# A change to a kernel

A Trainium2 kernel in Tile for eight cores. Each change is traced through the code before it is run; then its result is given, and at the end why.

## The inputs

From the reference program:

~~~python
kernel_name = 'mk_xattn_ffn_d1_seqx_r2_817f7c'
~~~

The reference program's inputs, by name, type and shape, before any split over the cores:

~~~text
x: bfloat16 [4, 1024, 512]
ctx_1024: bfloat16 [4, 1024, 512]
L0_ffn_W_r: bfloat16 [512, 512]
L0_ffn_W_k: bfloat16 [512, 512]
L0_ffn_W_v: bfloat16 [512, 512]
L0_ffn_mu_r: bfloat16 [512]
L0_ffn_mu_k: bfloat16 [512]
~~~

## The kernel

This version passes the check below.

~~~python
import numpy as np
import ml_dtypes
from contextlib import ExitStack
import concourse.bass as bass
from concourse import mybir
F32 = mybir.dt.float32
BF = mybir.dt.bfloat16
I32 = mybir.dt.int32
A = mybir.AluOpType
AF = mybir.ActivationFunctionType
BIG = 1.0e30
LANES, W, LAG = 32, 32, 2
S = (1024 + LAG * (LANES - 1)) // 2
CH = 32
NCH = (S + CH - 1) // CH
PADR = 64
RT = 5
SL = (PADR + RT * 128) * W
EPS = 1e-5
NT = NCH * CH + 1
GR = 8
TLAG = 18
NE = 644
NC = 69
def input_shard_spec():
    return {
        "x": (("core_a", "core_b"), None, None),
        "ctx_1024": (("core_a", "core_b"), None, None),
    }
def dap(t, off, dims):
    a = t[:].flatten() if len(t.shape) > 1 else t[:]
    return bass.AP(a.tensor, a.offset + off, [list(q) for q in dims])
def start_table():
    tab = np.zeros((2, NC), np.int32)
    for e in range(NC):
        if e < 32:
            f, b = (0, e), (0, 0, 31 - e)
        elif e < 64:
            f, b = (0, e - 32), (0, 0, max(30 - (e - 32), 0))
        else:
            di, db = [(1, 0), (0, 1), (2, 0), (1, 1), (0, 2)][e - 64]
            f, b = (di, 31), (1, db, 31)
        tab[0, e] = (S - 1 - f[0]) * 1024 + f[1]
        loc = 31 - b[0]
        tab[1, e] = (S - 1 - b[1] - LAG * loc) * 1024 + b[2] + W * loc
    return tab
def kernel(tc, ins, outs):
    nc = tc.nc
    x, ctx = ins["x"], ins["ctx_1024"]
    wr, wk, wv = ins["L0_ffn_W_r"], ins["L0_ffn_W_k"], ins["L0_ffn_W_v"]
    mur, muk = ins["L0_ffn_mu_r"], ins["L0_ffn_mu_k"]
    out = outs[0]
    DVE = nc.vector
    eye = np.eye(128, dtype=np.float32)
    tab_perm = nc.inline_tensor(np.stack([eye, eye[:, ::-1]]).astype(ml_dtypes.bfloat16), name="tab_perm")
    tab_jf = nc.inline_tensor(np.ascontiguousarray(eye[:, ::-1]), name="tab_jf")
    tab_dir = nc.inline_tensor(np.stack([np.zeros((128, 1)), np.ones((128, 1))]).astype(np.float32), name="tab_dir")
    tab_col = nc.inline_tensor(np.broadcast_to(np.arange(513, dtype=np.float32), (128, 513)).copy(), name="tab_col")
    tab_row = nc.inline_tensor((639.0 - 2048.0 - np.arange(NE, dtype=np.float32)).reshape(1, NE), name="tab_row")
    tab_pos = nc.inline_tensor(np.broadcast_to(1.0 + 4.0 * np.arange(NT, dtype=np.float32), (LANES, NT)).copy(), name="tab_pos")
    tab_start = nc.inline_tensor(start_table(), name="tab_start")
    edge = np.zeros((LANES, 1), np.float32)
    edge[LANES - 1] = BIG
    tab_edge = nc.inline_tensor(edge, name="tab_edge")
    pid = nc.partition_id()
    d = pid % 2
    with ExitStack() as st:
        cp = st.enter_context(tc.sbuf_pool(name="const", bufs=1))
        dp = st.enter_context(tc.tile_pool(name="dram", bufs=1, space=bass.MemoryType.DRAM))
        ps = st.enter_context(tc.psum_pool(name="ps", bufs=2))
        pst = st.enter_context(tc.psum_pool(name="pst", bufs=2))
        wp = st.enter_context(tc.sbuf_pool(name="work", bufs=2))
        dst = ExitStack()
        dpp = dst.enter_context(tc.sbuf_pool(name="dpp", bufs=1))
        epst = cp.tile([128, 1], F32, name="epst")
        nc.vector.memset(epst[:], EPS)
        perm = cp.tile([128, 128], BF, name="perm")
        dirv = cp.tile([128, 1], F32, name="dirv")
        nc.gpsimd.dma_start(out=perm[:], in_=tab_perm[bass.ds(d, 1), :, :].rearrange("o p f -> (o p) f"))
        Dd = dp.tile([LANES, SL], F32, name="Dd")
        pads = dpp.tile([LANES, 512], F32, name="pads")
        nc.vector.memset(pads[:], BIG)
        for q in range(PADR * W // 512):
            nc.gpsimd.dma_start(out=dap(Dd, q * 512, [[SL, LANES], [1, 512]]), in_=pads[:])
        xTh = dpp.tile([128, 4, 1024], BF, name="xTh")
        xTl = dpp.tile([128, 4, 1024], BF, name="xTl")
        cT = dpp.tile([128, 4, RT * 128], BF, name="cT")
        augx = dpp.tile([6, 1024], BF, name="augx")
        augc = dpp.tile([6, RT * 128], BF, name="augc")
        pos = dpp.tile([LANES, NT], F32, name="pos")
        nc.gpsimd.dma_start(out=pos[:], in_=tab_pos[:, :])
        def split3(src, cols, c0):
            h = wp.tile([128, 1], F32, name="sp_h")
            nc.gpsimd.tensor_copy(cols[:, c0:c0 + 1], src)
            nc.gpsimd.tensor_tensor(out=h[:], in0=src, in1=cols[:, c0:c0 + 1], op=A.subtract)
            nc.gpsimd.tensor_copy(cols[:, c0 + 1:c0 + 2], h[:])
            nc.gpsimd.tensor_tensor(out=cols[:, c0 + 2:c0 + 3], in0=h[:], in1=cols[:, c0 + 1:c0 + 2], op=A.subtract)
        def trans(dst_, src, pm):
            p = pst.tile([128, 512], BF, name="tp")
            for k in range(4):
                nc.tensor.transpose(p[:, k * 128:(k + 1) * 128], src[:, k * 128:(k + 1) * 128], pm[:])
            nc.scalar.copy(dst_, p[:].rearrange("p (k f) -> p k f", k=4))
        def tr_aug(dst_, cols, pm):
            p = pst.tile([128, 128], BF, name="tpa")
            nc.tensor.transpose(p[0:6, :], cols[:, 0:6], pm[:])
            nc.scalar.copy(dst_, p[0:6, :])
        def halfneg(src):
            hv = wp.tile([128, 1], F32, name="hv")
            nc.gpsimd.tensor_scalar(out=hv[:], in0=src, scalar1=-0.5, scalar2=None, op0=A.mult)
            return hv
        def ctile(t, q=None):
            ct = wp.tile([128, 512], BF, name="ct")
            off = t * 128 + d * (896 - 256 * t)
            (q or nc.sync).dma_start(out=ct[:], in_=ctx[0, bass.ds(off, 128), :])
            sq = wp.tile([128, 512], BF, name="junk")
            aa = wp.tile([128, 1], F32, name="caa")
            nc.scalar.activation(sq[:], ct[:], AF.Square, accum_out=aa[:])
            ha = halfneg(aa[:])
            cols = wp.tile([128, 6], BF, name="ccols")
            nc.gpsimd.memset(cols[:], 1.0)
            split3(ha[:], cols, 3)
            trans(cT[:, :, t * 128:(t + 1) * 128], ct, perm)
            tr_aug(augc[:, t * 128:(t + 1) * 128], cols, perm)
        def ln_stats(src, sfx, np_=128):
            bs = wp.tile([128, 6], F32, name="bs" + sfx)
            nc.vector.bn_stats(bs[0:np_, :], src)
            mv = wp.tile([128, 2], F32, name="mv" + sfx)
            nc.vector.bn_aggr(mv[0:np_, :], bs[0:np_, :])
            rs = wp.tile([128, 1], F32, name="rs" + sfx)
            nc.scalar.activation(rs[0:np_, :], mv[0:np_, 1:2], AF.Sqrt, bias=epst[0:np_, :])
            nc.vector.reciprocal(rs[0:np_, :], rs[0:np_, :])
            return mv, rs
        xin = [dpp.tile([128, 4, 512], BF, name=f"xin{i}", tag=f"wn{i}") for i in range(2)]
        xcols = dpp.tile([128, 8, 6], BF, name="xcols")
        nc.gpsimd.memset(xcols[:], 1.0)
        xmv = dpp.tile([128, 8, 2], F32, name="xmv")
        xrs = dpp.tile([128, 8], F32, name="xrs")
        keepx = {}
        def xload(t, q):
            off = t * 128 + d * (896 - 256 * t)
            q.dma_start(out=xin[t // 4][:, t % 4, :], in_=x[0, bass.ds(off, 128), :])
        def xA(t):
            bs = wp.tile([128, 6], F32, name="bsx")
            nc.vector.bn_stats(bs[:], xin[t // 4][:, t % 4, :])
            nc.vector.bn_aggr(xmv[:, t, :], bs[:])
            nc.scalar.activation(xrs[:, t:t + 1], xmv[:, t, 1:2], AF.Sqrt, bias=epst[:])
        def xB(t):
            rs = xrs[:, t:t + 1]
            nc.vector.reciprocal(rs, rs)
            xn = wp.tile([128, 512], F32, name="xn")
            nc.vector.tensor_scalar(out=xn[:], in0=xin[t // 4][:, t % 4, :], scalar1=xmv[:, t, 0:1], scalar2=rs, op0=A.subtract, op1=A.mult)
            xh = wp.tile([128, 512], BF, name="xh")
            nc.scalar.copy(xh[:], xn[:])
            xl = wp.tile([128, 512], BF, name="xl")
            nc.gpsimd.tensor_tensor(out=xl[:], in0=xn[:], in1=xh[:], op=A.subtract)
            hb = wp.tile([128, 1], F32, name="hb")
            nc.gpsimd.tensor_tensor(out=hb[:], in0=xmv[:, t, 1:2], in1=rs, op=A.mult)
            nc.gpsimd.tensor_scalar(out=hb[:], in0=hb[:], scalar1=rs, scalar2=-256.0, op0=A.mult, op1=A.mult)
            cols = xcols[:, t, :]
            split3(hb[:], cols, 0)
            trans(xTh[:, :, t * 128:(t + 1) * 128], xh, perm)
            tr_aug(augx[:, t * 128:(t + 1) * 128], cols, perm)
            keepx[t] = xl
        def xC(t):
            p = pst.tile([128, 512], BF, name="tp")
            for k in range(4):
                nc.tensor.transpose(p[:, k * 128:(k + 1) * 128], keepx[t][:, k * 128:(k + 1) * 128], perm[:])
            o = xTl[:, :, t * 128:(t + 1) * 128]
            i = p[:].rearrange("p (k f) -> p k f", k=4)
            if t < 4:
                nc.vector.tensor_copy(o, i)
            else:
                nc.scalar.copy(o, i)
        def dtile(r, c0, ncol):
            p = ps.tile([128, 512], F32, name="pd")
            rr = slice(r * 128, (r + 1) * 128)
            cc = slice(c0, c0 + ncol)
            for k in range(4):
                nc.tensor.matmul(p[:, 0:ncol], cT[:, k, rr], xTh[:, k, cc], start=(k == 0), stop=False)
                nc.tensor.matmul(p[:, 0:ncol], cT[:, k, rr], xTl[:, k, cc], start=False, stop=False)
            nc.tensor.matmul(p[:, 0:ncol], augc[:, rr], augx[:, cc], start=False, stop=True)
            d2 = wp.tile([128, 512], F32, name="d2")
            nc.scalar.activation(d2[:, 0:ncol], p[:, 0:ncol], AF.Relu, scale=-2.0)
            nc.scalar.activation(d2[:, 0:ncol], d2[:, 0:ncol], AF.Sqrt)
            nc.sync.dma_start(
                out=dap(Dd, (c0 // W) * SL + (PADR + r * 128) * W, [[W, 128], [SL, ncol // W], [1, W]]),
                in_=d2[:, 0:ncol].rearrange("p (l c) -> p l c", c=W))
        P33 = 33
        Dt = [dpp.tile([LANES, CH, P33], F32, name=f"Dt{i}") for i in range(2)]
        for t_ in Dt:
            nc.gpsimd.memset(t_[:, :, 0:1], 0.0)
            nc.gpsimd.memset(t_[0:1, :, 0:1], BIG)
        Rt = [dpp.tile([LANES, CH, P33], F32, name=f"Rt{i}") for i in range(2)]
        Mt = [dpp.tile([LANES, CH, P33], F32, name=f"Mt{i}") for i in range(2)]
        nc.gpsimd.memset(Mt[0][:, 0:2, 0:1], BIG)
        Rm = dpp.tile([LANES, P33], F32, name="Rm")
        nc.gpsimd.memset(Rm[:], BIG)
        nc.gpsimd.memset(Rm[0:1, 0:1], 0.0)
        E1 = [dpp.tile([LANES, GR, W], F32, name=f"E1{i}") for i in range(2)]
        E2 = [dpp.tile([LANES, GR, W], F32, name=f"E2{i}") for i in range(2)]
        Bt = [dpp.tile([LANES, GR, W], F32, name=f"Bt{i}") for i in range(4)]
        Tb = dpp.tile([LANES, NT, P33], I32, name="Tb")
        tiny = cp.tile([LANES, 1], F32, name="tiny")
        nc.gpsimd.memset(tiny[:], 1.0e-35)
        ka1 = cp.tile([LANES, 1], F32, name="ka1")
        nc.gpsimd.memset(ka1[:], -2047.5)
        khf = cp.tile([LANES, 1], F32, name="khf")
        nc.gpsimd.memset(khf[:], 0.5)
        def loadD(k, s0=0, n=CH):
            nc.sync.dma_start(
                out=Dt[k % 2][:, s0:s0 + n, 1:33],
                in_=dap(Dd, (k * CH + s0 + PADR) * W, [[SL - LAG * W, LANES], [W, n], [1, W]]))
        def Rrow(t, a, b):
            if t < 0:
                return Rm[:, a:b]
            return Rt[(t // CH) % 2][:, t % CH, a:b]
        def Mrow(t, a, b):
            return Mt[(t // CH) % 2][:, t % CH, a:b]
        def xD(q):
            dtile(0, q * 128, 128)
            loadD(0, q * 8, 8)
        mask = [31] + list(range(31))
        where = {}
        ng = [0]
        def bulk(t0, n):
            g = ng[0]
            ng[0] += 1
            for q in range(n):
                where[t0 + q] = (g % 4, q)
            k, o = t0 // CH, t0 % CH
            e1, e2, b = E1[g % 2], E2[g % 2], Bt[g % 4]
            R, M = Rt[k % 2], Mt[k % 2]
            a = 0
            if o == 0:
                nc.gpsimd.tensor_tensor(out=e1[:, 0, :], in0=Rrow(t0 - 1, 1, 33), in1=Rrow(t0 - 1, 0, 32), op=A.subtract)
                a = 1
            nc.gpsimd.tensor_tensor(out=e1[:, a:n, :], in0=R[:, o - 1 + a:o - 1 + n, 1:33], in1=R[:, o - 1 + a:o - 1 + n, 0:32], op=A.subtract)
            nc.gpsimd.tensor_tensor(out=e2[:, 0:n, :], in0=R[:, o:o + n, 0:32], in1=M[:, o:o + n, 1:33], op=A.subtract)
            nc.scalar.activation(e1[:, 0:n, :], e1[:, 0:n, :], AF.Sign, bias=tiny[:])
            nc.scalar.activation(e1[:, 0:n, :], e1[:, 0:n, :], AF.Identity, scale=-2048.5, bias=ka1[:])
            nc.scalar.activation(e2[:, 0:n, :], e2[:, 0:n, :], AF.Sign, bias=tiny[:])
            nc.scalar.activation(e2[:, 0:n, :], e2[:, 0:n, :], AF.Identity, scale=0.5, bias=khf[:])
            nc.gpsimd.tensor_tensor(out=e2[:, 0:n, :], in0=e2[:, 0:n, :], in1=e1[:, 0:n, :], op=A.mult)
            pa = pos[:, t0 + 1:t0 + 1 + n]
            pb = bass.AP(pa.tensor, pa.offset, [list(q) for q in pa.ap] + [[0, W]])
            nc.gpsimd.tensor_tensor(out=b[:, 0:n, :], in0=e2[:, 0:n, :], in1=pb, op=A.add)
        def tmax(t):
            nc.vector.tensor_tensor(out=Tb[:, t + 1, 1:33], in0=Tb[:, t, 0:32], in1=Bt[where[t][0]][:, where[t][1], :], op=A.max)
        wt = {}
        def wprep(nm, w_, m_):
            wn = dpp.tile([128, 4, 512], BF, name="wn", tag="wn1" if nm == "r" else "wn0")
            nc.sync.dma_start(out=wn[:], in_=w_[:, :].rearrange("(n p) c -> p n c", p=128))
            w1 = cp.tile([128, 4, 512], BF, name="w1" + nm)
            if m_ is not None:
                w2 = cp.tile([128, 4, 512], BF, name="w2" + nm)
                mb_ = cp.tile([128, 4], BF, name="mub" + nm)
                nc.sync.dma_start(out=mb_[:], in_=m_[:].rearrange("(k p) -> p k", p=128))
                mf = cp.tile([128, 4], F32, name="muf" + nm)
                nc.gpsimd.tensor_copy(mf[:], mb_[:])
                mn = cp.tile([128, 4], F32, name="mun" + nm)
                nc.gpsimd.tensor_scalar(out=mn[:], in0=mf[:], scalar1=-1.0, scalar2=1.0, op0=A.mult, op1=A.add)
                wt[nm + "2"] = w2
            for k in range(4):
                p = pst.tile([128, 512], BF, name="tp")
                for n in range(4):
                    nc.tensor.transpose(p[:, n * 128:(n + 1) * 128], wn[:, n, k * 128:(k + 1) * 128], ident[:])
                if m_ is None:
                    nc.scalar.copy(w1[:, k, :], p[:])
                else:
                    nc.scalar.activation(w1[:, k, :], p[:], AF.Identity, scale=mf[:, k:k + 1])
                    nc.scalar.activation(w2[:, k, :], p[:], AF.Identity, scale=mn[:, k:k + 1])
            wt[nm] = w1
        with tc.manual_schedule(engines={nc.vector.engine, nc.sync.engine}):
            ctile(0, nc.scalar)
            for q in range(8):
                xload(q, nc.sync)
            prog = "A0 A1 B0 A2 B1 A3 B2 C0 D0 B3 C1 D1 A4 C2 D2 A5 B4 C3 D3 A6 B5 A7 B6 B7 C4 C5 C6 C7"
            fn = {"A": xA, "B": xB, "C": xC, "D": xD}
            for w_ in prog.split():
                fn[w_[0]](int(w_[1]))
            dtile(0, 512, 512)
            loadD(1)
            nc.gpsimd.tensor_scalar(out=Tb[:, :, 0], in0=pos[:], scalar1=-1.0, scalar2=None, op0=A.add)
            nc.gpsimd.memset(Tb[:, 0, 1:33], 0)
            ev = cp.tile([1, NE], I32, name="ev")
            nc.gpsimd.memset(ev[:], 0)
            tot = cp.tile([LANES, NC], F32, name="tot")
            nc.gpsimd.memset(tot[:], -3.0e38)
            mx = cp.tile([LANES, 32], F32, name="mx")
            nc.gpsimd.memset(mx[:], 0.0)
            me = cp.tile([LANES, 32], F32, name="me")
            nc.gpsimd.memset(me[:], 0.0)
            for t in range(S):
                k = t // CH
                if t % CH == 4 and k >= 1 and k + 1 < NCH:
                    loadD(k + 1)
                    if k % 4 == 1 and k // 4 + 1 < RT:
                        r = k // 4 + 1
                        ctile(r)
                        dtile(r, 0, 512)
                        if r < 4:
                            dtile(r, 512, 512)
                if t == 64:
                    ident = cp.tile([128, 128], BF, name="ident")
                    nc.sync.dma_start(out=ident[:], in_=tab_perm[0, :, :])
                    jf = cp.tile([128, 128], F32, name="jf")
                    nc.sync.dma_start(out=jf[:], in_=tab_jf[:, :])
                    nc.sync.dma_start(out=dirv[:], in_=tab_dir[bass.ds(d, 1), :, :].rearrange("o p f -> (o p) f"))
                    edg = cp.tile([LANES, 1], F32, name="edg")
                    nc.sync.dma_start(out=edg[:], in_=tab_edge[:, :])
                    stt = cp.tile([1, NC], I32, name="stt")
                    nc.sync.dma_start(out=stt[:], in_=tab_start[bass.ds(d, 1), :])
                    rowc = cp.tile([1, NE], F32, name="rowc")
                    nc.sync.dma_start(out=rowc[:], in_=tab_row[:, :])
                    col = cp.tile([128, 513], F32, name="col")
                    nc.sync.dma_start(out=col[:], in_=tab_col[:, :])
                if t == 160:
                    wprep("k", wk, muk)
                if t == 224:
                    wprep("r", wr, mur)
                if t == 288:
                    wprep("v", wv, None)
                if t == 352:
                    cN = cp.tile([128, 8, 512], BF, name="cN")
                    nc.sync.dma_start(out=cN[:], in_=ctx[0, :, :].rearrange("(n p) c -> p n c", p=128))
                    xm = cp.tile([128, 4, 512], BF, name="xm")
                    nc.sync.dma_start(out=xm[:], in_=x[0, bass.ds(d * 512, 512), :].rearrange("(n p) c -> p n c", p=128))
                    xhalo = cp.tile([1, 512], BF, name="xhalo")
                    nc.sync.dma_start(out=xhalo[:], in_=x[0, bass.ds(d * 511, 1), :])
                nc.vector.tensor_tensor(out=Mrow(t, 1, 33), in0=Rrow(t - 1, 0, 32), in1=Rrow(t - 1, 1, 33), op=A.min)
                if t >= 1 and t + 1 < S:
                    nc.vector.stream_shuffle(Mrow(t + 1, 0, 1), Rrow(t - 1, 32, 33), mask)
                nc.vector.tensor_tensor_scan(Rrow(t, 0, 33), Mrow(t, 0, 33), Dt[k % 2][:, t % CH, :], BIG, A.min, A.add)
                if t >= TLAG:
                    tmax(t - TLAG)
                if t % GR == GR - 1:
                    bulk(t - GR + 1, GR)
                if t == S - 4:
                    bulk(S - 7, 4)
            bulk(S - 3, 3)
            pay = cp.tile([LANES, 34], F32, name="pay")
            nc.vector.tensor_copy(pay[:, 33:34], Rrow(S - 3, 32, 33))
            nc.vector.tensor_copy(pay[:, 32:33], Rrow(S - 2, 32, 33))
            nc.vector.tensor_copy(pay[:, 0:32], Rrow(S - 1, 1, 33))
            pe = cp.tile([LANES, 8, 34], F32, name="pe")
            with tc.collective(replica_groups=[list(range(8))], shared_outs=[pe[:]], sems=1) as cc:
                (rs_,) = cc.sems
                cc.remote_dma_broadcast_einops(pe[:], pay[:], remote_sem=rs_, repeat="R p f -> S p R f")
                cc.wait_inc(rs_, 16, acquire=[pe[:]])
            for t in range(S - TLAG, S):
                tmax(t)
            vp = (nc.vector.partition_id() // 2) * 2
            pr0 = cp.tile([LANES, 2, 34], F32, name="pr0")
            nc.vector.tensor_copy(pr0[:], pe[:, bass.ds(vp, 2), :])
            xr_ = cp.tile([LANES, 34], F32, name="xr_")
            nc.vector.stream_shuffle(xr_[:], pr0[:, 1, :], [31 - q for q in range(32)])
            yr_ = cp.tile([LANES, 3], F32, name="yr_")
            nc.vector.stream_shuffle(yr_[:], pr0[:, 1, 31:34], [max(30 - q, 0) for q in range(32)])
            nc.vector.tensor_scalar(out=yr_[:], in0=yr_[:], scalar1=edg[:], scalar2=None, op0=A.add)
            f = pr0[:, 0, :]
            def rev(ap, n):
                return bass.AP(ap.tensor, ap.offset + n - 1, [list(ap.ap[0]), [-1, n]])
            def neg(o, a_, b_):
                nc.vector.scalar_tensor_tensor(out=o, in0=a_, scalar=-1.0, in1=b_, op0=A.mult, op1=A.subtract)
            neg(tot[:, 0:32], f[:, 0:32], rev(xr_[:, 0:32], 32))
            neg(tot[:, 32:63], f[:, 0:31], rev(xr_[:, 0:31], 31))
            neg(tot[:, 64:65], f[:, 32:33], yr_[:, 0:1])
            neg(tot[:, 65:66], f[:, 31:32], yr_[:, 1:2])
            neg(tot[:, 66:67], f[:, 33:34], yr_[:, 0:1])
            neg(tot[:, 67:68], f[:, 32:33], yr_[:, 1:2])
            neg(tot[:, 68:69], f[:, 31:32], yr_[:, 2:3])
            mi = cp.tile([LANES, 8], mybir.dt.uint32, name="mi")
            nc.vector.max(mx[:, 0:8], tot[:])
            nc.vector.max_index(mi[:], mx[:, 0:8], tot[:])
            nc.vector.tensor_copy(me[:, 0:1], mi[:, 0:1])
            met = cp.tile([LANES, 32], F32, name="met")
            nc.vector.transpose(met[:], me[:])
            mxt = cp.tile([LANES, 32], F32, name="mxt")
            nc.vector.transpose(mxt[:], mx[:])
            mx2 = cp.tile([1, 8], F32, name="mx2")
            mi2 = cp.tile([1, 8], mybir.dt.uint32, name="mi2")
            nc.vector.max(mx2[:], mxt[0:1, :])
            nc.vector.max_index(mi2[:], mx2[:], mxt[0:1, :])
            mie = cp.tile([1, 32], I32, name="mie")
            nc.vector.tensor_copy(mie[:], met[0:1, :])
            mil = cp.tile([1, 1], I32, name="mil")
            nc.vector.tensor_copy(mil[:], mi2[:, 0:1])
        eng = nc.sync
        sg1 = 1 - (eng.partition_id() % 2) * 2
        WHY = "the backtrack only visits cells of the table and stops when the row turns negative"
        with tc.tile_critical(name="walk"):
            ri, rj, rv, rt, rx, rs0 = [eng.alloc_register(n) for n in ("wi", "wj", "wv", "wt", "wx", "ws")]
            def alu(o, x_, y_, op):
                eng.reg_alu(o, x_, y_, op)
            def idx(rg, lo, hi):
                return nc.s_assert_within(eng.snap(rg, donate=True), lo, hi, skip_runtime_bounds_check_because=WHY)
            l0 = eng.value_load(mil[0:1, 0:1], min_val=0, max_val=LANES - 1)
            e0 = eng.value_load(mie[0:1, bass.ds(l0, 1)], min_val=0, max_val=NC - 1)
            eng.reg_load(rv, stt[0:1, bass.ds(e0, 1)])
            alu(ri, rv, 10, A.logical_shift_right)
            alu(rt, ri, 1024, A.mult)
            alu(rj, rv, rt, A.subtract)
            eng.reg_mov(rv, sg1 * l0)
            alu(rt, rv, LAG, A.mult)
            alu(ri, ri, rt, A.subtract)
            alu(rt, rv, W, A.mult)
            alu(rj, rj, rt, A.add)
            alu(rt, rj, ri, A.subtract)
            alu(rt, rt, 2048, A.add)
            alu(rt, rt, 2, A.mult)
            eng.reg_mov(rs0, 639)
            alu(rs0, rs0, ri, A.subtract)
            eng.store(ev[0:1, bass.ds(idx(rs0, 0, NE - 1), 1)], rt)
            def hop(lane, ra, rb):
                alu(ra, ri, 33, A.mult)
                alu(ra, ra, rj, A.add)
                alu(ra, ra, (LAG * lane + 1) * 33 + 1 - W * lane, A.add)
                eng.reg_load(rv, Tb[:].rearrange("p a b -> p (a b)")[lane:lane + 1, bass.ds(idx(ra, 0, NT * 33 - 1), 1)])
                alu(rx, rv, 2, A.logical_shift_right)
                alu(rt, rx, LAG * lane + 1, A.subtract)
                alu(rj, rj, ri, A.subtract)
                alu(rj, rj, rt, A.add)
                alu(rx, rx, 4, A.mult)
                alu(rx, rv, rx, A.subtract)
                alu(rv, rx, 1, A.logical_shift_right)
                alu(ri, rt, rv, A.subtract)
                alu(rt, rv, 2, A.mult)
                alu(rx, rx, rt, A.subtract)
                alu(rj, rj, rx, A.subtract)
                alu(rt, rj, ri, A.subtract)
                alu(rt, rt, 2048, A.add)
                alu(rt, rt, 2, A.mult)
                alu(rt, rt, rv, A.add)
                alu(rb, rx, ri, A.subtract)
                alu(rb, rb, 639, A.add)
                eng.store(ev[0:1, bass.ds(idx(rb, 0, NE - 1), 1)], rt)
            def rjge(v):
                return eng.snap(rj, donate=True) >= v
            for grp in range(LANES // 8 - 1, -1, -1):
                with eng.If_cmp(rj, grp * 8 * W, "IS_GE"):
                    for lane in range(grp * 8 + 7, grp * 8 - 1, -1):
                        regs = [eng.alloc_register(f"w{c}{lane}") for c in "abcd"]
                        with eng.If_cmp(rj, lane * W, "IS_GE"):
                            hop(lane, *regs[0:2])
                            with eng.While(lambda: rjge(lane * W)):
                                hop(lane, *regs[2:4])
                        for r_ in regs:
                            eng.free_register(r_)
        dst.close()
        lp = st.enter_context(tc.sbuf_pool(name="late", bufs=1))
        evu = lp.tile([1, NE], I32, name="evu")
        nc.vector.tensor_scalar(out=evu[:], in0=ev[:], scalar1=1, scalar2=None, op0=A.bitwise_and)
        evk = lp.tile([1, NE], I32, name="evk")
        nc.vector.tensor_scalar(out=evk[:], in0=ev[:], scalar1=1, scalar2=None, op0=A.logical_shift_right)
        U = lp.tile([1, NE], F32, name="Uf")
        nc.gpsimd.tensor_copy(U[:], evu[:])
        Kf = lp.tile([1, NE], F32, name="Kf")
        nc.vector.tensor_copy(Kf[:], evk[:])
        keep = lp.tile([1, NE], F32, name="keep")
        nc.vector.tensor_scalar(out=keep[:], in0=Kf[:], scalar1=0.0, scalar2=None, op0=A.is_equal)
        fill = lp.tile([1, NE], F32, name="fill")
        nc.vector.tensor_tensor_scan(fill[:], keep[:], Kf[:], 0.0, A.mult, A.add)
        unc = lp.tile([1, NE], F32, name="unc")
        nc.vector.tensor_scalar(out=unc[:], in0=fill[:], scalar1=0.0, scalar2=4097.0, op0=A.is_equal, op1=A.mult)
        ES = lp.tile([1, 2, NE], F32, name="ES")
        nc.vector.tensor_tensor(out=ES[:, 0, :], in0=fill[:], in1=rowc[:], op=A.add)
        nc.vector.scalar_tensor_tensor(out=ES[:, 1, 0:640], in0=ES[:, 0, 1:641], scalar=1.0, in1=U[:, 1:641], op0=A.add, op1=A.subtract)
        nc.vector.tensor_tensor(out=ES[:, 1, 0:640], in0=ES[:, 1, 0:640], in1=unc[:, 0:640], op=A.add)
        one = lp.tile([1, 1], F32, name="one")
        nc.gpsimd.memset(one[:], 1.0)
        pm = ps.tile([128, 512], F32, name="pm", tag="pd")
        for a in range(2):
            for n in range(5):
                nc.tensor.matmul(pm[:, a * 5 + n:a * 5 + n + 1], ES[0:1, a, n * 128:(n + 1) * 128], one[:], start=True, stop=True)
        mine = lp.tile([128, 10], F32, name="mine")
        nc.vector.tensor_copy(mine[:], pm[:, 0:10])
        every = lp.tile([128, 8, 10], F32, name="every")
        with tc.collective(replica_groups=[list(range(8))], shared_outs=[every[:]], sems=1) as cc:
            (rs2,) = cc.sems
            cc.remote_dma_broadcast_einops(every[:], mine[:], remote_sem=rs2, repeat="R p f -> S p R f")
            cc.wait_inc(rs2, 16, acquire=[every[:]])
        pr = lp.tile([128, 2, 10], F32, name="pr")
        nc.vector.tensor_copy(pr[:], every[:, bass.ds((nc.vector.partition_id() // 2) * 2, 2), :])
        jp = ps.tile([128, 512], F32, name="jp", tag="pd")
        nc.tensor.matmul(jp[:, 0:10], jf[:], pr[:, 0, :], start=True, stop=True)
        L0 = lp.tile([128, 2, 8], F32, name="L0")
        L1 = lp.tile([128, 2, 8], F32, name="L1")
        nc.vector.memset(L0[:, 0, 5:8], 9000.0)
        nc.vector.memset(L0[:, 1, 5:8], -9000.0)
        nc.vector.memset(L1[:, 0, 0:3], 9000.0)
        nc.vector.memset(L1[:, 1, 0:3], -9000.0)
        nc.vector.tensor_scalar(out=L1[:, :, 3:8], in0=pr[:, 1, :].rearrange("p (a n) -> p a n", a=2), scalar1=-1.0, scalar2=1023.0, op0=A.mult, op1=A.add)
        nc.vector.tensor_copy(L0[:, 0, 0:5], rev(jp[:, 5:10], 5))
        nc.vector.tensor_copy(L0[:, 1, 0:5], rev(jp[:, 0:5], 5))
        LH = lp.tile([128, 2, 8], F32, name="LH")
        nc.vector.tensor_tensor(out=LH[:, 0, :], in0=L0[:, 0, :], in1=L1[:, 0, :], op=A.min)
        nc.vector.tensor_tensor(out=LH[:, 1, :], in0=L0[:, 1, :], in1=L1[:, 1, :], op=A.max)
        shv = lp.tile([128, 1], F32, name="shv")
        nc.vector.tensor_scalar(out=shv[:], in0=dirv[:], scalar1=512.0, scalar2=-1.0, op0=A.mult, op1=A.add)
        half = lp.tile([128, 8], F32, name="half")
        nc.vector.tensor_tensor(out=half[:], in0=LH[:, 1, :], in1=LH[:, 0, :], op=A.subtract)
        nc.vector.tensor_scalar(out=half[:], in0=half[:], scalar1=0.5, scalar2=None, op0=A.mult)
        nmid = lp.tile([128, 8], F32, name="nmid")
        nc.vector.tensor_tensor(out=nmid[:], in0=LH[:, 1, :], in1=LH[:, 0, :], op=A.add)
        nc.vector.tensor_scalar(out=nmid[:], in0=nmid[:], scalar1=-0.5, scalar2=shv[:], op0=A.mult, op1=A.add)
        Sel = lp.tile([128, 8, 513], BF, name="Sel")
        for n in range(8):
            g = lp.tile([128, 513], F32, name=f"selg{n % 2}", tag=f"selg{n % 2}")
            nc.scalar.activation(g[:], col[:], AF.Abs, bias=nmid[:, n:n + 1])
            nc.vector.tensor_scalar(out=Sel[:, n, :], in0=g[:], scalar1=half[:, n:n + 1], scalar2=None, op0=A.is_le)
        x1 = lp.tile([128, 4, 512], F32, name="x1")
        hT = lp.tile([128, 4, 513], BF, name="hT")
        def ln_h(m):
            mv, rs = ln_stats(x1[:, m, :], "h")
            hh = wp.tile([128, 512], BF, name="hh", tag="xh")
            nc.vector.tensor_scalar(out=hh[:], in0=x1[:, m, :], scalar1=mv[:, 0:1], scalar2=rs[:], op0=A.subtract, op1=A.mult)
            trans(hT[:, :, 1 + m * 128:1 + (m + 1) * 128], hh, ident)
        def attn(m):
            p = ps.tile([128, 512], F32, name="pd")
            for n in range(8):
                nc.tensor.matmul(p[:], Sel[:, n, 1 + m * 128:1 + (m + 1) * 128], cN[:, n, :], start=(n == 0), stop=(n == 7))
            nc.vector.tensor_tensor(out=x1[:, m, :], in0=p[:], in1=xm[:, m, :], op=A.add)
            ln_h(m)
        def halo():
            p = ps.tile([128, 512], F32, name="pd2")
            for n in range(8):
                nc.tensor.matmul(p[0:1, :], Sel[:, n, 0:1], cN[:, n, :], start=(n == 0), stop=(n == 7))
            xh1 = lp.tile([1, 512], F32, name="xh1")
            nc.vector.tensor_tensor(out=xh1[:], in0=p[0:1, :], in1=xhalo[:], op=A.add)
            mvh, rsh = ln_stats(xh1[:], "o", 1)
            nc.vector.tensor_tensor(out=rsh[0:1, :], in0=rsh[0:1, :], in1=dirv[0:1, :], op=A.mult)
            hhh = lp.tile([1, 512], BF, name="hhh")
            nc.vector.tensor_scalar(out=hhh[:], in0=xh1[:], scalar1=mvh[0:1, 0:1], scalar2=rsh[0:1, :], op0=A.subtract, op1=A.mult)
            p = pst.tile([128, 512], BF, name="tp")
            for k in range(4):
                nc.tensor.transpose(p[:, 2 * k:2 * k + 1], hhh[0:1, k * 128:(k + 1) * 128], ident[0:1, 0:1])
            nc.vector.tensor_copy(hT[:, :, 0:1], p[:, 0:8].rearrange("p (k f) -> p k f", f=2)[:, :, 0:1])
        kaT = lp.tile([128, 4, 512], BF, name="kaT")
        oo = lp.tile([128, 4, 512], BF, name="oo")
        eo = [lp.tile([128, 8, 512], BF, name=f"eo{m}") for m in range(4)]
        def ffn(hv):
            t0 = hv * 256
            for dd in range(4):
                p = ps.tile([128, 512], F32, name="pd")
                ds_ = slice(dd * 128, (dd + 1) * 128)
                for k in range(4):
                    nc.tensor.matmul(p[:, 0:256], wt["k"][:, k, ds_], hT[:, k, 1 + t0:257 + t0], start=(k == 0), stop=False)
                    nc.tensor.matmul(p[:, 0:256], wt["k2"][:, k, ds_], hT[:, k, t0:256 + t0], start=False, stop=(k == 3))
                rl = wp.tile([128, 256], F32, name="rl")
                nc.scalar.activation(rl[:], p[:, 0:256], AF.Relu)
                nc.vector.tensor_tensor(out=kaT[:, dd, t0:t0 + 256], in0=rl[:], in1=rl[:], op=A.mult)
            for m in (2 * hv, 2 * hv + 1):
                p = ps.tile([128, 512], F32, name="pd2")
                for k in range(4):
                    nc.tensor.matmul(p[:], hT[:, k, 1 + m * 128:129 + m * 128], wt["r"][:, k, :], start=(k == 0), stop=False)
                    nc.tensor.matmul(p[:], hT[:, k, m * 128:128 + m * 128], wt["r2"][:, k, :], start=False, stop=(k == 3))
                sg = wp.tile([128, 512], F32, name="sg", tag="xn")
                nc.scalar.activation(sg[:], p[:], AF.Sigmoid)
                p2 = ps.tile([128, 512], F32, name="pd2")
                for k in range(4):
                    nc.tensor.matmul(p2[:], kaT[:, k, m * 128:(m + 1) * 128], wt["v"][:, k, :], start=(k == 0), stop=(k == 3))
                nc.vector.tensor_tensor(out=sg[:], in0=sg[:], in1=p2[:], op=A.mult)
                nc.vector.tensor_tensor(out=oo[:, m, :], in0=sg[:], in1=x1[:, m, :], op=A.add)
                with tc.collective(replica_groups=[list(range(8))], shared_outs=[eo[m][:]], sems=1) as cc:
                    (rs3,) = cc.sems
                    cc.remote_dma_broadcast_einops(eo[m][:], oo[:, m, :], remote_sem=rs3, repeat="R p f -> S p R f")
                    cc.wait_inc(rs3, 16, acquire=[eo[m][:]])
                nc.sync.dma_start(out=out[:, :, :].rearrange("b t c -> (b t) c").rearrange("(r m p) c -> m p r c", r=8, p=128)[m],
                                  in_=eo[m][:])
        attn(0)
        attn(1)
        halo()
        attn(2)
        attn(3)
        ffn(0)
        ffn(1)
~~~

## The check

Each version is built for the chip and then run in the instruction-level simulator with its race detector on. The run must end, and the outputs must be finite and agree with the reference within bounds. A version can fail by a data race, a semaphore race, a deadlock, NaN or inf, wrong values, a read of memory that it has not written, or a refusal by the build. The simulator fills memory that was never written with NaN and refuses most reads of bytes that still belong to an earlier tile. Tile gives a tile its slot at its first write; tiles of one tag take their slots in the order in which the code first writes them, while other ready work may be reordered; a deadlock over slots is found when the kernel is built. The race detector takes semaphore waits and drains, with what follows from them, as order. Queue order serves between TensorE's matmuls and transposes, except in the row-tile case below; on another engine it does not order a compute instruction's write after an earlier compute instruction's read, whatever the distance. It also counts as data races, when nothing orders them, two engines on one PSUM bank and 32-partition quadrant, reads included; two matmuls from different row tiles of one tiling mode into one bank and quadrant; and two Pool instructions in which different Q7 cores both read or both write the same 16 partitions, the cores being counted from each operand's start partition. A wait on an engine's compute instruction covers its earlier compute instructions. Most reads of SBUF or PSUM bytes last written under another tensor's name are refused, padding included.

## Change 1, to the kernel above

~~~diff
--- before.py
+++ after.py
@@ -18,8 +18,8 @@
 SL = (PADR + RT * 128) * W
 EPS = 1e-5
 NT = NCH * CH + 1
-GR = 8
-TLAG = 18
+GR = 16
+TLAG = 36
 NE = 644
 NC = 69
 def input_shard_spec():
@@ -78,10 +78,10 @@
         dirv = cp.tile([128, 1], F32, name="dirv")
         nc.gpsimd.dma_start(out=perm[:], in_=tab_perm[bass.ds(d, 1), :, :].rearrange("o p f -> (o p) f"))
         Dd = dp.tile([LANES, SL], F32, name="Dd")
-        pads = dpp.tile([LANES, 512], F32, name="pads")
+        pads = dpp.tile([LANES, GR, W], F32, name="pads", tag="E21")
         nc.vector.memset(pads[:], BIG)
         for q in range(PADR * W // 512):
-            nc.gpsimd.dma_start(out=dap(Dd, q * 512, [[SL, LANES], [1, 512]]), in_=pads[:])
+            nc.gpsimd.dma_start(out=dap(Dd, q * 512, [[SL, LANES], [1, 512]]), in_=pads[:].rearrange("p a b -> p (a b)"))
         xTh = dpp.tile([128, 4, 1024], BF, name="xTh")
         xTl = dpp.tile([128, 4, 1024], BF, name="xTl")
         cT = dpp.tile([128, 4, RT * 128], BF, name="cT")
@@ -101,9 +101,9 @@
                 nc.tensor.transpose(p[:, k * 128:(k + 1) * 128], src[:, k * 128:(k + 1) * 128], pm[:])
             nc.scalar.copy(dst_, p[:].rearrange("p (k f) -> p k f", k=4))
         def tr_aug(dst_, cols, pm):
-            p = pst.tile([128, 128], BF, name="tpa")
-            nc.tensor.transpose(p[0:6, :], cols[:, 0:6], pm[:])
-            nc.scalar.copy(dst_, p[0:6, :])
+            p = pst.tile([128, 512], BF, name="tpa")
+            nc.tensor.transpose(p[0:6, 0:128], cols[:, 0:6], pm[:])
+            nc.scalar.copy(dst_, p[0:6, 0:128])
         def halfneg(src):
             hv = wp.tile([128, 1], F32, name="hv")
             nc.gpsimd.tensor_scalar(out=hv[:], in0=src, scalar1=-0.5, scalar2=None, op0=A.mult)
@@ -139,38 +139,73 @@
         def xload(t, q):
             off = t * 128 + d * (896 - 256 * t)
             q.dma_start(out=xin[t // 4][:, t % 4, :], in_=x[0, bass.ds(off, 128), :])
+        sp = dpp.tile([128, 9, 3], BF, name="sp")
+        caa = dpp.tile([128, 1], F32, name="caa0")
         def xA(t):
             bs = wp.tile([128, 6], F32, name="bsx")
             nc.vector.bn_stats(bs[:], xin[t // 4][:, t % 4, :])
             nc.vector.bn_aggr(xmv[:, t, :], bs[:])
-            nc.scalar.activation(xrs[:, t:t + 1], xmv[:, t, 1:2], AF.Sqrt, bias=epst[:])
+        def xR(b):
+            nc.scalar.activation(xrs[:, b:b + 4], xmv[:, b:b + 4, 1], AF.Sqrt, bias=epst[:])
+            nc.vector.reciprocal(xrs[:, b:b + 4], xrs[:, b:b + 4])
         def xB(t):
-            rs = xrs[:, t:t + 1]
-            nc.vector.reciprocal(rs, rs)
             xn = wp.tile([128, 512], F32, name="xn")
-            nc.vector.tensor_scalar(out=xn[:], in0=xin[t // 4][:, t % 4, :], scalar1=xmv[:, t, 0:1], scalar2=rs, op0=A.subtract, op1=A.mult)
+            nc.vector.tensor_scalar(out=xn[:], in0=xin[t // 4][:, t % 4, :], scalar1=xmv[:, t, 0:1], scalar2=xrs[:, t:t + 1], op0=A.subtract, op1=A.mult)
             xh = wp.tile([128, 512], BF, name="xh")
             nc.scalar.copy(xh[:], xn[:])
             xl = wp.tile([128, 512], BF, name="xl")
             nc.gpsimd.tensor_tensor(out=xl[:], in0=xn[:], in1=xh[:], op=A.subtract)
-            hb = wp.tile([128, 1], F32, name="hb")
-            nc.gpsimd.tensor_tensor(out=hb[:], in0=xmv[:, t, 1:2], in1=rs, op=A.mult)
-            nc.gpsimd.tensor_scalar(out=hb[:], in0=hb[:], scalar1=rs, scalar2=-256.0, op0=A.mult, op1=A.mult)
-            cols = xcols[:, t, :]
-            split3(hb[:], cols, 0)
-            trans(xTh[:, :, t * 128:(t + 1) * 128], xh, perm)
-            tr_aug(augx[:, t * 128:(t + 1) * 128], cols, perm)
-            keepx[t] = xl
-        def xC(t):
+            keepx[t] = (xh, xl)
+        def xH(t):
+            trans(xTh[:, :, t * 128:(t + 1) * 128], keepx[t][0], perm)
+        def xL(t):
             p = pst.tile([128, 512], BF, name="tp")
             for k in range(4):
-                nc.tensor.transpose(p[:, k * 128:(k + 1) * 128], keepx[t][:, k * 128:(k + 1) * 128], perm[:])
+                nc.tensor.transpose(p[:, k * 128:(k + 1) * 128], keepx[t][1][:, k * 128:(k + 1) * 128], perm[:])
             o = xTl[:, :, t * 128:(t + 1) * 128]
             i = p[:].rearrange("p (k f) -> p k f", k=4)
-            if t < 4:
-                nc.vector.tensor_copy(o, i)
-            else:
-                nc.scalar.copy(o, i)
+            nc.vector.tensor_copy(o, i)
+        def xsplit(b, eng, withc):
+            n = 5 if withc else 4
+            hb = dpp.tile([128, 5], F32, name=f"hb{b}")
+            h1 = dpp.tile([128, 5], F32, name=f"hc{b}")
+            if withc:
+                eng.tensor_scalar(out=hb[:, 4:5], in0=caa[:], scalar1=-0.5, scalar2=None, op0=A.mult)
+            eng.tensor_tensor(out=hb[:, 0:4], in0=xmv[:, b:b + 4, 1], in1=xrs[:, b:b + 4], op=A.mult)
+            yield
+            eng.tensor_tensor(out=hb[:, 0:4], in0=hb[:, 0:4], in1=xrs[:, b:b + 4], op=A.mult)
+            yield
+            eng.tensor_scalar(out=hb[:, 0:4], in0=hb[:, 0:4], scalar1=-256.0, scalar2=None, op0=A.mult)
+            yield
+            v = sp[:, b:b + n, :] if b == 0 else sp[:, 5:9, :]
+            eng.tensor_copy(v[:, :, 0], hb[:, 0:n])
+            yield
+            eng.tensor_tensor(out=h1[:, 0:n], in0=hb[:, 0:n], in1=v[:, :, 0], op=A.subtract)
+            yield
+            eng.tensor_copy(v[:, :, 1], h1[:, 0:n])
+            yield
+            eng.tensor_tensor(out=v[:, :, 2], in0=h1[:, 0:n], in1=v[:, :, 1], op=A.subtract)
+            yield
+            eng.tensor_copy(xcols[:, b:b + 4, 0:3], v[:, 0:4, :])
+            if withc:
+                eng.tensor_copy(ccol[:, 3:6], sp[:, 4, :])
+            p = pst.tile([128, 512], BF, name="tpa")
+            for q in range(4):
+                nc.tensor.transpose(p[0:6, q * 128:(q + 1) * 128], xcols[:, b + q, :], perm[:])
+            nc.scalar.copy(augx[:, b * 128:(b + 4) * 128], p[0:6, :])
+            if withc:
+                tr_aug(augc[:, 0:128], ccol, perm)
+        ccol = dpp.tile([128, 6], BF, name="ccol")
+        nc.gpsimd.memset(ccol[:], 1.0)
+        def ctile0():
+            ct = wp.tile([128, 512], BF, name="ct")
+            off = d * 896
+            nc.scalar.dma_start(out=ct[:], in_=ctx[0, bass.ds(off, 128), :])
+            return ct
+        def ctile0b(ct):
+            sq = wp.tile([128, 512], BF, name="junk")
+            nc.scalar.activation(sq[:], ct[:], AF.Square, accum_out=caa[:])
+            trans(cT[:, :, 0:128], ct, perm)
         def dtile(r, c0, ncol):
             p = ps.tile([128, 512], F32, name="pd")
             rr = slice(r * 128, (r + 1) * 128)
@@ -221,6 +256,10 @@
             loadD(0, q * 8, 8)
         mask = [31] + list(range(31))
         where = {}
+        nt = [0]
+        groups = [(q, GR) for q in range(0, 528, GR)] + [(528, S - 528)]
+        def lim(t):
+            return nt[0] + 1 if t < S - 20 else nt[0] + 1
         ng = [0]
         def bulk(t0, n):
             g = ng[0]
@@ -270,14 +309,71 @@
                     nc.scalar.activation(w1[:, k, :], p[:], AF.Identity, scale=mf[:, k:k + 1])
                     nc.scalar.activation(w2[:, k, :], p[:], AF.Identity, scale=mn[:, k:k + 1])
             wt[nm] = w1
-        with tc.manual_schedule(engines={nc.vector.engine, nc.sync.engine}):
-            ctile(0, nc.scalar)
+        with tc.manual_schedule(engines={e_.engine for e_ in (nc.vector, nc.sync, nc.scalar, nc.gpsimd, nc.tensor)}):
+            dum = cp.tile([128, 1], F32, name="dum")
+            nc.scalar.activation(dum[:], epst[:], AF.Sqrt)
+            ct0 = ctile0()
             for q in range(8):
                 xload(q, nc.sync)
-            prog = "A0 A1 B0 A2 B1 A3 B2 C0 D0 B3 C1 D1 A4 C2 D2 A5 B4 C3 D3 A6 B5 A7 B6 B7 C4 C5 C6 C7"
-            fn = {"A": xA, "B": xB, "C": xC, "D": xD}
-            for w_ in prog.split():
-                fn[w_[0]](int(w_[1]))
+            for q in range(4):
+                xA(q)
+            ctile0b(ct0)
+            xR(0)
+            g = xsplit(0, nc.vector, True)
+            xB(0)
+            next(g)
+            xB(1)
+            next(g)
+            xH(0)
+            next(g)
+            next(g)
+            xL(0)
+            next(g)
+            xH(1)
+            next(g)
+            xB(2)
+            next(g)
+            xL(1)
+            next(g, None)
+            dtile(0, 0, 128)
+            xB(3)
+            xH(2)
+            dtile(0, 128, 128)
+            loadD(0, 0, 8)
+            xA(4)
+            xL(2)
+            xH(3)
+            dtile(0, 256, 128)
+            loadD(0, 8, 8)
+            xA(5)
+            xL(3)
+            dtile(0, 384, 128)
+            loadD(0, 16, 8)
+            xA(6)
+            xA(7)
+            xR(4)
+            loadD(0, 24, 8)
+            g = xsplit(4, nc.gpsimd, False)
+            xB(4)
+            xB(5)
+            next(g)
+            next(g)
+            xH(4)
+            xL(4)
+            xB(6)
+            next(g)
+            next(g)
+            xH(5)
+            xL(5)
+            xB(7)
+            next(g)
+            next(g)
+            next(g)
+            xH(6)
+            xL(6)
+            next(g, None)
+            xH(7)
+            xL(7)
             dtile(0, 512, 512)
             loadD(1)
             nc.gpsimd.tensor_scalar(out=Tb[:, :, 0], in0=pos[:], scalar1=-1.0, scalar2=None, op0=A.add)
@@ -290,6 +386,7 @@
             nc.gpsimd.memset(mx[:], 0.0)
             me = cp.tile([LANES, 32], F32, name="me")
             nc.gpsimd.memset(me[:], 0.0)
+        with tc.manual_schedule(engines={nc.vector.engine, nc.sync.engine}):
             for t in range(S):
                 k = t // CH
                 if t % CH == 4 and k >= 1 and k + 1 < NCH:
@@ -331,13 +428,13 @@
                 if t >= 1 and t + 1 < S:
                     nc.vector.stream_shuffle(Mrow(t + 1, 0, 1), Rrow(t - 1, 32, 33), mask)
                 nc.vector.tensor_tensor_scan(Rrow(t, 0, 33), Mrow(t, 0, 33), Dt[k % 2][:, t % CH, :], BIG, A.min, A.add)
-                if t >= TLAG:
-                    tmax(t - TLAG)
-                if t % GR == GR - 1:
-                    bulk(t - GR + 1, GR)
-                if t == S - 4:
-                    bulk(S - 7, 4)
-            bulk(S - 3, 3)
+                while nt[0] <= t - TLAG:
+                    tmax(nt[0])
+                    nt[0] += 1
+                for g0, gn in groups:
+                    if g0 + gn - 1 == t and t < S - 1:
+                        bulk(g0, gn)
+            bulk(*groups[-1])
             pay = cp.tile([LANES, 34], F32, name="pay")
             nc.vector.tensor_copy(pay[:, 33:34], Rrow(S - 3, 32, 33))
             nc.vector.tensor_copy(pay[:, 32:33], Rrow(S - 2, 32, 33))
@@ -347,7 +444,7 @@
                 (rs_,) = cc.sems
                 cc.remote_dma_broadcast_einops(pe[:], pay[:], remote_sem=rs_, repeat="R p f -> S p R f")
                 cc.wait_inc(rs_, 16, acquire=[pe[:]])
-            for t in range(S - TLAG, S):
+            for t in range(nt[0], S):
                 tmax(t)
             vp = (nc.vector.partition_id() // 2) * 2
             pr0 = cp.tile([LANES, 2, 34], F32, name="pr0")
@@ -546,9 +643,9 @@
                 for k in range(4):
                     nc.tensor.matmul(p[:, 0:256], wt["k"][:, k, ds_], hT[:, k, 1 + t0:257 + t0], start=(k == 0), stop=False)
                     nc.tensor.matmul(p[:, 0:256], wt["k2"][:, k, ds_], hT[:, k, t0:256 + t0], start=False, stop=(k == 3))
-                rl = wp.tile([128, 256], F32, name="rl")
-                nc.scalar.activation(rl[:], p[:, 0:256], AF.Relu)
-                nc.vector.tensor_tensor(out=kaT[:, dd, t0:t0 + 256], in0=rl[:], in1=rl[:], op=A.mult)
+                rl = wp.tile([128, 512], F32, name="rl", tag="d2")
+                nc.scalar.activation(rl[:, 0:256], p[:, 0:256], AF.Relu)
+                nc.vector.tensor_tensor(out=kaT[:, dd, t0:t0 + 256], in0=rl[:, 0:256], in1=rl[:, 0:256], op=A.mult)
             for m in (2 * hv, 2 * hv + 1):
                 p = ps.tile([128, 512], F32, name="pd2")
                 for k in range(4):
~~~

### Trace

1. The hunks, in order.
- `GR` 8→16 and `TLAG` 18→36: shapes of `E1`, `E2`, `Bt`, and the `tmax` delay.
- `pads` becomes `[32, 16, 32]` with tag `E21`, shared with `E2[1]`.
- `tr_aug` takes a `[128, 512]` PSUM tile, tag `tpa`.
- The x preparation splits into `xA`, `xR`, `xB`, `xH`, `xL` and a generator `xsplit`; new tiles `sp`, `caa0`, `hb0/4`, `hc0/4`, `ccol`.
- `ctile0`/`ctile0b` replace `ctile(0)`.
- `nt`, `groups`, and an uncalled `lim`.
- The prologue becomes a hand-ordered block over five engines; `dum` is new; a second block covers the row loop.
- `tmax` and `bulk` are driven by `nt[0]` and `groups`.
- `rl` becomes `[128, 512]` under tag `d2`.

2. Do the groups cover every row? `S = (1024 + 62) // 2 = 543`. `range(0, 528, 16)` gives 33 groups, 0 to 512, and the last is `(528, 15)`, rows 528–542. Inside the loop a group runs at `t = g0 + 15` (15, 31, …, 527); `t < S - 1` excludes 542, and `bulk(*groups[-1])` follows the loop. Each row appears once.

3. Are `bulk` indices inside the tiles? For (0,16), `o = 0`: row 0 takes `Rm`, then `R[:, 0:15]` feeds `e1[:, 1:16]`. For (16,16): `R[:, 15:31]`. For (528,15): `k = 16, o = 16`, `R[:, 15:30]`, `M[:, 16:31]`, `pos[:, 529:544]`, width 545. No group crosses a 32-row chunk. The last writes and reads only `0:15` of its tiles, so no unwritten bytes are read.

4. Can `tmax` reach a `Bt` entry before its write, or after reuse? At row t it handles t−36; the owning group was issued by row t−36+15 = t−21. Group g reuses `Bt[g % 4]` at row 16g+15; group g−4's last row is 16g−49, consumed at row 16g−13. For g = 33, group 29 ends at row 479, consumed at 515. After the loop `nt[0] = 507`, and the tail runs 507–542 over groups 31–33, in three distinct buffers. The DVE never waits on a `bulk` written later.

5. The `E21` sharing: `nc.vector.memset(pads[:], BIG)` writes 512 values; four DMAs read them before `E2[1]` is first written at t=31. The shapes match, and `E2[1]` is fully written (n=16) before its first read. `PADR * W // 512 = 4`, so the pad rows are unchanged. Slot reuse waits for those DMAs.

6. Does the generator finish before its results are used? It has seven yields, so the eighth call ends it. First group: one call after `xB(0)`, one after `xB(1)`, two after `xH(0)`, one each after `xL(0)`, `xH(1)`, `xB(2)`, then `next(g, None)`: eight. `augx[:, 0:512]` and `augc[:, 0:128]` are thus written before `dtile(0, 0, 128)`. Second group: 2+2+3+1 = eight, before `dtile(0, 512, 512)`. `ccol` is bound and memset before the first `next`.

7. The values: `hb` is var·rs·rs·(−256), as before; column 4 is −0.5·`caa`. `xcols[:, :, 3:6]` keeps its ones and `ccol[:, 0:3]` keeps ones while `sp[:, 4, :]` fills 3:6, the old layout. `sp[:, 0:5]` and `sp[:, 5:9]` are disjoint. `xR(0)` follows `xA(0..3)`, and `xR(4)` follows `xA(4..7)`. GpSimd touches only SBUF there; its operands start at partition 0.

8. Could in-order engines deadlock over two-slot tags? `xB(2)` needs the slots of `xh(0)` and `xl(0)`; `xH(0)` and `xL(0)` precede it. `xB(3)` follows `xH(1)`, `xL(1)`. `xB(4)` and `xB(5)` follow `xH/xL` of 2 and 3; `xB(6)` follows those of 4, and `xB(7)` those of 5. Each `tp` or `tpa` tile is copied out immediately after its transposes in code. Every slot wait points backwards, so no cycle forms. `ct0` and one later `ct` also fit.

9. PSUM: `tp` 2, `tpa` 2, `pd` 2, `pd2` 2 make eight banks, the total. Four BF transposes of 128 columns fill 1 KiB of one bank; the Trainium skill's PSUM page calls such packing fine because nothing accumulates. `augx` copies `p[0:6, :]`, all 512 columns written; `tr_aug` reads only 0:128.

10. Do the first loads precede their data? `loadD(0, 0, 8)` needs lanes with 2l ≤ 7, so columns below 128; `dtile(0,0,128)` is earlier. `loadD(0, 8, 8)` needs l ≤ 7: tiles 0 and 1. Rows 16–23 need l ≤ 11, tiles 0–2, and rows 24–31 need all four. All precede. Other lanes read pad rows. `dtile(0,128,128)` follows `xH(1)`, `xL(1)`; 256 follows `xL(2)`; 384 follows `xL(3)`.

11. SBUF grows: eight tiles by 1024 B, less `pads` 2048 and `rl` 2048. In bytes padded to 32. `cp`: small constants 416, `ev` 2592, `tot/mx/me` 544, `ident/jf` 768, `edg/stt` 320, `rowc` 2592, `col` 2080, weights 20480, mu 192, `cN` 8192, `xm` 4096, `xhalo` 1024, payload tiles 2240, `dum` 32: 45568. `wp`: (2048+1024+1024+2048+1024+1024 + 11·32)·2 = 17088. `dpp`: `xTh/xTl` 16384, `cT` 5120, `augx/augc` 3328, `pos` 2208, `xin` 8192, small 448, `Dt/Rt/Mt` 25344, `Rm` 160, `E1/E2/Bt` 16384, `Tb` 71968: 149536. Total 212192. The Trainium skill's SBUF page leaves about 208 KiB. It fits with about 600 B left, a margin that small hidden reservations could consume.

12. Remaining: `rl` under `d2` has the same shape, and reads only the `0:256` it wrote. `xL` copies PSUM on the DVE, which is legal. `dum` is written and never read. `lim` does nothing.

13. Weighing: indices, slots and order close. The riskiest new access is the reuse of `Bt[g % 4]`, closed by `while nt[0] <= t - TLAG:`, which drains group g−4 28 rows earlier. The remaining doubt is the margin of about 600 B of step 11, so a pass is forecast, with a build refusal for space the main alternative.

Verdict before the run: it passes the check (chance of passing: 81 in 100).

### Result

The version passed the check.

## Why change 1 passed

A near version read memory that it had not written, or went out of bounds:

~~~text
concourse.bass_interp.WorkerFailure: Worker process crashed during simulation: 2 (exit code 1), 3 (exit code 1), 5 (exit code 1)
Worker 2 raised RuntimeError: Attempt to read data for sbuf tensor Tb_169 (id: 39) accessed memory that's uninitialized
(The other workers' errors are in this exception's `raised`, and on stderr.)
~~~

From that version to this one:

~~~diff
--- before.py
+++ after.py
@@ -258,5 +258,5 @@
         where = {}
         nt = [0]
-        groups = [(q, GR) for q in range(0, 496, GR)] + [(q, 8) for q in range(496, 536, 8)] + [(536, 4), (540, S - 540)]
+        groups = [(q, GR) for q in range(0, 528, GR)] + [(528, S - 528)]
         def lim(t):
             return nt[0] + 1 if t < S - 20 else nt[0] + 1
@@ -428,9 +428,6 @@
                 if t >= 1 and t + 1 < S:
                     nc.vector.stream_shuffle(Mrow(t + 1, 0, 1), Rrow(t - 1, 32, 33), mask)
-                if t >= S - 20 and nt[0] < t - 16:
-                    tmax(nt[0])
-                    nt[0] += 1
                 nc.vector.tensor_tensor_scan(Rrow(t, 0, 33), Mrow(t, 0, 33), Dt[k % 2][:, t % CH, :], BIG, A.min, A.add)
-                while nt[0] <= t - TLAG and nt[0] < lim(t):
+                while nt[0] <= t - TLAG:
                     tmax(nt[0])
                     nt[0] += 1
~~~

The easiest place to break is the four-deep `Bt` ring, indexed by `Bt[g % 4]`. It is safe only if every row of group g−4 whose slot group g rewrites has gone through `tmax` before group g is computed. Tile orders conflicting accesses as the code writes them, so a late `tmax` reads the new group's data without any race.

Here `groups` keeps 16 rows up to the last group, which has 15. Group g−4 ends at row 16g−49, and `while nt[0] <= t - TLAG:` consumes it at row 16g−13. Group g is computed at row 16g+15; the last is computed after row 542 against 515.

The near version uses groups of 8 rows from row 496, then of 4 and 3, so the ring spans fewer rows. After row 535 its `nt[0]` is 500, yet `bulk(528, 8)` rewrites slots 0–7 of `Bt[3]`, where rows 500–503 sit in slots 4–7. Then `bulk(536, 4)` overwrites rows 504–507 and `bulk(540, 3)` rows 512–514, all unconsumed. `tmax` thus stores wrong row codes in `Tb`. Likely the walk follows one to an unwritten cell, such as row 544 outside column 0, giving the "uninitialized" message on `Tb`. The rule comes from the code. The message does not name the reading instruction.

On a chip. No chip run of this version is shown, and a pass in the simulator leaves that open.

The trace in hindsight. The forecast was right. Step 4 decided it: it compared the row that consumes group g−4 with the row that computes group g, which is the margin lost by the near version. One number in step 13 is too wide: "drains group g−4 28 rows earlier" holds for groups 4 to 32, but group 33 is computed after row 542 and group 29 is drained at row 515, which is 27 rows. The result settles the doubt of step 11. Its sum recounts to 45568 + 17088 + 149536 = 212192 bytes, about 600 below the limit of about 212,800, and the build accepted the kernel. The eight generator calls of step 6 and the eight banks of step 9 also recount. No step rested on left-out lines.

To carry over. When group size or consumer lag changes over a ring of buffers, compare, group by group and especially where sizes change at the tail, the row that consumes the old group with the row that rewrites its buffer. Tile's ordering keeps a too-late consumer race-free but gives it the wrong group's data.
